# A change to a kernel

A Trainium2 kernel in raw Bass. Each change is traced through the code before it is run; then its result is given, and at the end why.

## The inputs

From the reference program:

~~~python
kernel_name = 'mk_gnn_ffn_d2_gnn_r16_2277e5'
~~~

The reference program's inputs, by name, type and shape:

~~~text
x: float32 [3125, 256]
src: int32 [100000]
dst: int32 [100000]
L0_gnn_W1: float32 [256, 256]
L0_gnn_a_src1: float32 [8, 32]
L0_gnn_a_dst1: float32 [8, 32]
L0_gnn_b1: float32 [256]
L0_gnn_W2: float32 [256, 256]
L0_gnn_a_src2: float32 [1, 256]
L0_gnn_a_dst2: float32 [1, 256]
L0_gnn_b2: float32 [256]
L0_ffn_gamma: float32 [256]
L0_ffn_beta: float32 [256]
L0_ffn_Wr: float32 [256, 8]
L0_ffn_br: float32 [8]
L0_ffn_W1: float32 [8, 256, 512]
L0_ffn_b1: float32 [8, 512]
L0_ffn_W2: float32 [8, 512, 256]
L0_ffn_b2: float32 [8, 256]
L1_gnn_Wq: float32 [256, 256]
L1_gnn_bq: float32 [256]
L1_gnn_Wk: float32 [256, 256]
L1_gnn_bk: float32 [256]
L1_gnn_Wv: float32 [256, 256]
L1_gnn_bv: float32 [256]
L1_gnn_Wp: float32 [256, 256]
L1_gnn_bp: float32 [256]
L1_gnn_ln_g: float32 [256]
L1_gnn_ln_b: float32 [256]
L1_gnn_W1: float32 [1024, 256]
L1_gnn_b1: float32 [1024]
L1_gnn_W2: float32 [256, 1024]
L1_gnn_b2: float32 [256]
L1_ffn_sW1: float32 [256, 256]
L1_ffn_sb1: float32 [256]
L1_ffn_sW2: float32 [256, 128]
L1_ffn_sb2: float32 [128]
L1_ffn_sW3: float32 [128, 256]
L1_ffn_sb3: float32 [256]
L1_ffn_eW1: float32 [4, 256, 128]
L1_ffn_eb1: float32 [4, 128]
L1_ffn_eW2: float32 [4, 128, 64]
L1_ffn_eb2: float32 [4, 64]
L1_ffn_eW3: float32 [4, 64, 256]
L1_ffn_eb3: float32 [4, 256]
L1_ffn_gW: float32 [256, 4]
L1_ffn_gb: float32 [4]
~~~

## The kernel

This version passes the check below. Parts that the changes do not touch are left out, as marked.

~~~python
from contextlib import ExitStack
import concourse.bass as bass
from concourse import mybir
P = 128
N = 3125
NT = -(-N // P)
NP = NT * P
LAST = N - (NT - 1) * P
F = 256
KF = F // P
HEADS = 8
E = 100000
EP = 125
EJ = E // EP
KEYS = 1024
CELLS = NP * NP
CH = 400
NCH = NP // CH
NB = NCH * NT
PAD = 16384000
STEPS = 1024
ST = 5
NL = NT // ST
TC = 5
TN = TC * P
TH = TN // 2
NTC = NT // TC
# ... lines 28 to 42 left out
class Core:
    def __init__(self, nc, ctx):
        self.nc, self.ctx, self.count, self.used = nc, ctx, 0, []
# ... lines 46 to 61 left out
    def sb(self, ctx, name, shape, dt=F32):
        self.count += 1
        return ctx.enter_context(self.nc.sbuf_tensor(f"{name}_{self.count}", shape, dt))
    def ps(self, ctx, name, shape, dt=F32):
        self.count += 1
        return ctx.enter_context(self.nc.psum_tensor(f"{name}_{self.count}", shape, dt))
# ... lines 68 to 76 left out
FREE_UNIT, FREE_SHIFT, FREE_MASK = 13 * BANK_PERIOD, 15, 255
SETS = 4
IN_TABLE = "made on the chip from 807 tiles and 200 blocks, never negative"
GROUP = 5
def merged(k):
    return k * (k + 1) // 2
def stage_front(core, a, g, g2, keys, count, tile):
# ... lines 84 to 90 stand in the diff
        part = core.sb(ctx, "parts", [P, 3, EJ + NT], I32)
        low = core.sb(ctx, "key_low", [P, EJ + NT])
        other = core.sb(ctx, "keys_other", [P, KEYS])
        row = core.sb(ctx, "row_number", [P, 4], I32)
        bit = core.sb(ctx, "row_bits", [P, TURNS + 1], I32)
        sign = core.sb(ctx, "row_signs", [P, TURNS + 1])
        diag = core.sb(ctx, "sign_diagonals", [P, TURNS, P])
        high = core.sb(ctx, "upper_keys", [P, 512])
        normed = g2.place[:, NT * (F + H):NT * (F + H) + 8 * F].rearrange("p (t f) -> p t f", f=F)
# ... lines 100 to 103 left out
        h = g2.place[:, 0:NT * (F + H)].rearrange("p (t f) -> p t f", f=F + H)
        ab = core.sb(ctx, "a_rows", [P, 4, F])
        wa = core.sb(ctx, "w_times_a", [P, KF, F])
        wd = core.sb(ctx, "w_dst", [P, KF, H])
        wd2 = core.sb(ctx, "w_dst_2", [P, KF, 1])
        es = core.sb(ctx, "es", [P, NT, H])
        pad = core.sb(ctx, "pad", [P, NT])
        top = core.sb(ctx, "top", [P, H])
        allm = core.sb(ctx, "greatest", [P, H])
        av = core.sb(ctx, "a_factor", [P, NT, H])
# ... lines 114 to 124 left out
        s_w, s_w2, s_wx, s_proj, s_h, s_far, s_top, s_all, s_bias, s_exp = (core.sem(n) for n in (
# ... lines 126 to 135 left out
        with nc.Block() as block:
            @block.sync
            def _(sp):
                sp.dma_start(g.wx[:, :, 0:F], a["L0_gnn_W1"].rearrange("(k p) n -> p k n", p=P)).then_inc(s_w, 16)
                for k, r in enumerate((a["L0_gnn_a_src1"], a["L0_gnn_a_dst1"])):
                    sp.dma_start(ab[:, k, :], r.rearrange("h d -> (h d)").partition_broadcast(P)).then_inc(s_w, 16)
# ... lines 142 to 145 left out
                for c in range(NTC):
                    first, whole = c * TC, TC if c < NTC - 1 else TC - 1
                    sp.dma_start(X[:, first:first + whole, :],
                                 a["x"][first * P:(first + whole) * P, :].rearrange("(t p) f -> p t f", p=P)).then_inc(s_x[c], 16)
                sp.dma_start(X[0:LAST, NT - 1, :], a["x"][(NT - 1) * P:N, :]).then_inc(s_x[NTC - 1], 16)
                sp.dma_start(g2.wx[:, :, 0:F], a["L0_gnn_W2"].rearrange("(k p) n -> p k n", p=P)).then_inc(s_w2, 16)
                for k, r in enumerate((a["L0_gnn_a_src2"], a["L0_gnn_a_dst2"])):
                    sp.dma_start(ab[:, 2 + k, :], r.rearrange("h d -> (h d)").partition_broadcast(P)).then_inc(s_w2, 16)
                sp.wait_ge(s_w, 48)
                sp.wait_ge(s_ids, 32)
                for c in range(NTC):
                    sp.wait_ge(s_x[c], 16 if c < NTC - 1 else 32)
                sp.wait_ge(s_w2, 48)
            @block.gpsimd
            def _(pool):
                nc.gpsimd.iota(row[:, 0:1], pattern=[[0, 1]], base=0, channel_multiplier=1).then_inc(s_num, 1)
                for r in range(2):
                    nc.gpsimd.iota(ids[:, r, EJ:EJ + NT], pattern=[[1, NT]], base=0, channel_multiplier=NT).then_inc(s_num, 1)
                nc.gpsimd.memset(ident[:, :], 0.0).then_inc(s_id, 1)
                pool.wait_ge(s_id, 1)
                nc.gpsimd.affine_select(out=ident[:, :], in_=ident[:, :], compare_op=ALU.not_equal, fill=1.0,
                                        base=0, pattern=[[-1, P]], channel_multiplier=1).then_inc(s_id, 1)
                nc.gpsimd.memset(pad[:, :], 0.0).then_inc(s_far, 1)
                pool.wait_ge(s_far, 1)
                nc.gpsimd.affine_select(out=pad[:, :], in_=pad[:, :], compare_op=ALU.is_ge, fill=-1e30, base=N - 1,
                                        pattern=[[-P, NT]], channel_multiplier=-1).then_inc(s_far, 1)
                nc.gpsimd.iota(count[:, :], pattern=[[1, STEPS]], base=0, channel_multiplier=0,
                               allow_small_or_imprecise_dtypes=True).then_inc(s_far, 1)
# ... lines 174 to 178 left out
            def _(act):
                def normalize(n):
                    for t in tiles_of(n):
                        nc.scalar.activation(normed[:, t % 8, :], X[:, t, :], ACT.Identity, scale=std[:, t:t + 1], bias=shift[:, t:t + 1]
                                             ).then_inc(s_norm, 1)
                def turn(n):
                    m = len(tiles_of(n)) * P
                    for k in range(KF):
                        act.wait_ge(s_flip, KF * n + k + 1)
                        nc.scalar.copy(XT[:, k, 4 * n * P:4 * n * P + m], flip[:, k, 0:m]).then_inc(s_turn, 1)
                def take_h(n):
                    for t in tiles_of(n):
                        act.wait_ge(s_proj, t + 1)
                        nc.scalar.copy(h[:, t, :], proj[:, t % 2, 0:F + H]).then_inc(s_h, 1)
                act.wait_ge(s_id, 2)
                act.wait_ge(s_sign, 1)
                for q in range(TURNS):
                    nc.scalar.activation(diag[:, q, :], ident[:, :], ACT.Copy, scale=sign[:, q:q + 1]).then_inc(s_diag, 1)
# ... lines 197 to 207 left out
                for q in range(TURNS):
# ... lines 209 to 213 left out
                    nc.scalar.copy(high[:, :], rows[:, 1, :]).then_inc(s_high, 1)
                    if q == 1:
                        act.wait_ge(s_bias, 1)
                        for j in range(H):
                            nc.scalar.activation(av[:, :, j], es[:, :, j], ACT.Exp, bias=bA[:, j:j + 1], scale=0.2).then_inc(s_exp, 1)
                            nc.scalar.activation(g.kap[:, :, j], es[:, :, j], ACT.Exp, bias=g.bias[:, j:j + 1], scale=0.8
                                                 ).then_inc(s_exp, 1)
# ... lines 221 to 264 left out
            def _(dve):
# ... lines 266 to 270 left out
                def greatest():
                    dve.wait_ge(s_h, NT)
                    dve.wait_ge(s_far, 2)
                    link(nc.vector.tensor_tensor(es[:, :, :], h[:, :, F:F + H], pad[:, :].unsqueeze(2).to_broadcast([P, NT, H]), ALU.add))
                    nc.vector.tensor_reduce(top[:, :], es[:, :, :].rearrange("p t h -> p h t"), AX.X, ALU.max).then_inc(s_top, 1)
                def biases():
                    dve.wait_ge(s_all, 1)
                    link(nc.vector.tensor_tensor(es[:, :, :], h[:, :, F:F + H], allm[:, :].unsqueeze(1).to_broadcast([P, NT, H]), ALU.min))
                    link(nc.vector.tensor_scalar(bA[:, :], allm[:, :], -0.2, BIAS_A, ALU.mult, ALU.add))
                    nc.vector.tensor_scalar(g.bias[:, :], allm[:, :], -0.8, BIAS_K, ALU.mult, ALU.add).then_inc(s_bias, 1)
                def second_src():
                    dve.wait_ge(s_w2, 48)
                    times_a(2, g2.wx, g2.wx[:, :, F], 1)
                def second_dst():
                    times_a(3, g2.wx, wd2[:, :, 0], 1)
                    link(nc.vector.tensor_copy(g2.wdb[:, :, :, :], wd2[:, :, :].unsqueeze(3).to_broadcast([P, KF, 1, P])))
                def messages(i):
                    dve.wait_ge(s_exp, 2 * H)
# ... lines 289 to 295 stand in the diff
                    elif q == 1:
                        biases()
                    elif q < 2 + H // 2:
                        messages(q - 2)
                def before_rows(q):
                    if q == 0:
# ... lines 302 to 309 left out
                link(nc.vector.tensor_scalar(row[:, 1:2], row[:, 0:1], 1, None, ALU.logical_shift_right))
                link(nc.vector.tensor_tensor(row[:, 2:3], row[:, 0:1], row[:, 1:2], ALU.bitwise_xor))
                for q in range(TURNS):
                    nc.vector.tensor_scalar(bit[:, q:q + 1], row[:, 2:3], q, 1, ALU.logical_shift_right, ALU.bitwise_and)
                link(nc.vector.tensor_scalar(bit[:, TURNS:TURNS + 1], row[:, 0:1], 1, None, ALU.bitwise_and))
                nc.vector.tensor_scalar(sign[:, :], bit[:, :], -2.0, 1.0, ALU.mult, ALU.add).then_inc(s_sign, 1)
                dve.wait_ge(s_w, 48)
                times_a(0, g.wx, g.wx[:, :, F:F + H], H)
                times_a(1, g.wx, wd[:, :, :], H)
                nc.vector.tensor_copy(g.wdb[:, :, :, :], wd[:, :, :].unsqueeze(3).to_broadcast([P, KF, H, P])).then_inc(s_wx, 1)
# ... lines 320 to 345 left out
                for k in range(1, MERGES + 1):
                    q = k - ROW_BITS - 1
                    for j in range(q, -1, -1):
                        b, out, m = (keys, other, 1 << j) if n % 2 else (other, keys, 1 << j)
                        if j == q:
                            before_columns(q)
                            for half in range(2):
                                dve.wait_ge(s_cols, 2 * q + half + 1)
                                dve.wait_ge(s_high, 3 * q + half + 1)
# ... lines 355 to 378 left out
def stage_steps(core, keys, count, tile, d_of, s_of, at_step, at_block, place):
    nc = core.nc
    G = KEYS // P
    H = STEPS // 2
# ... lines 383 to 471 left out
def stage_counts(core, d_of, s_of, at_step, at_block, place):
# ... lines 473 to 476 left out
    with ExitStack() as ctx:
# ... lines 478 to 485 left out
        acc = core.ps(ctx, "acc", [P, 8, 512])
        flat = acc[:, :, :].rearrange("p b n -> p (b n)")
        s_num, s_zero, s_hs, s_hd, s_step, s_free, s_copy, s_clr = (core.sem(n) for n in (
            "numbers_made", "zero_made", "src_hot", "dst_hot", "step_added", "bank_free", "block_copied", "dve"))
        s_out = [core.sem("group_stored") for _ in range(2)]
        with nc.Block() as block:
# ... lines 492 to 508 left out
            def _(act):
# ... lines 510 to 515 left out
                with act.Fori(0, NCH // 2) as i:
                    for v in range(2):
                        c = 2 * i + v
                        done = steps_until(c, 0)
                        for t in range(NT):
# ... lines 521 to 525 left out
                            nc.scalar.copy(out[:, m % 2, t % GROUP, :], acc[:, t % BANKS, 0:CH]).then_inc(s_copy, 1)
# ... lines 527 to 529 left out
                            nc.scalar.copy(acc[:, t % BANKS, 0:CH], zero[:, :]).then_inc(s_free, 1)
            @block.tensor
            def _(pe):
# ... lines 533 to 535 left out
                ins.then_inc(s_free, BANKS)
                nc.tensor.sem_inc(s_step, 2 * SET)
                with pe.Fori(0, STEPS // SET // SETS) as i:
                    for u in range(SETS):
# ... lines 540 to 545 left out
                        for m in range(SET):
                            g, s = m // TURN, m % TURN
                            if s == 0:
                                pe.wait_ge(s_free, (word[g] >> FREE_SHIFT) & FREE_MASK)
# ... lines 550 to 553 left out
            def _(dve):
# ... lines 555 to 557 left out
                nc.vector.tensor_copy(num4[:, :, :], num[:, 0:P].unsqueeze(2).to_broadcast([P, P, TURN])).then_inc(s_clr, 1)
                nc.vector.tensor_copy(num2[:, :, :], num[:, :].unsqueeze(2).to_broadcast([P, CH, TWO])).then_inc(s_clr, 1)
# ... lines 560 to 570 left out
def stage_edges(core, a, g, g2):
    with ExitStack() as ctx:
# ... lines 573 to 581 left out
        stage_counts(core, d_of, s_of, at_step, at_block, g2.place)
# ... lines 583 to 585 left out
def load_counts(core, sp, cbuf, s_c, s_used, per, start=0):
    nc, C = core.nc, core.C
    rows = C[0:CELLS, 0:1].rearrange("(l t p d) o -> l p t (d o)", t=ST, p=P, d=NP)
    def load(slot, part, cols):
        sp.dma_start(cbuf[:, slot, :, :], rows[part][:, :, cols]).then_inc(s_c[slot], 16)
    def round_of_two(i, parts):
        for m in parts:
            sp.wait_ge(s_used, i * 2 * per + (m + 1) * (per // NL) + start)
            n = m + 2
            load(n % 2, n % NL, bass.ds((2 * i + n // NL) * CH, CH))
    for n in range(2):
        load(n, n, slice(0, CH))
    with sp.Fori(0, NCH // 2 - 1) as i:
        round_of_two(i, range(2 * NL))
    round_of_two(NCH // 2 - 1, range(2 * NL - 2))
def wait_counts(eng, s_c, i, u, part):
    n = u * NL + part
    eng.wait_ge(s_c[n % 2], (i * NL + n // 2 + 1) * 16)
# ... lines 604 to 631 stand in the diff
         s_proj, s_h) = (
            core.sem(n) for n in (
                "bias_in", "constants_set", "relu_made", "maxima_made", "rows_made", "rho_raw", "rho_bounded", "w_made",
                "w_used", "acc_read", "inverted", "divided", "elu_part_made", "upper_made", "y_done", "bias_added", "last_done",
# ... lines 636 to 678 stand in the diff
            pool.wait_ge(s_inv, r + 1)
# ... lines 680 to 686 stand in the diff
        def divide(dve, r):
            dve.wait_ge(s_wide, (r + 1) * Q * 16)
# ... lines 689 to 713 stand in the diff
                ins = nc.tensor.matmul(slot(t), XT[:, k, t * P:(t + 1) * P], g2.wx[:, k, :], start=(k == 0), stop=(k == KF - 1))
            ins.then_inc(s_proj, 1)
# ... lines 716 to 736 stand in the diff
                sp.dma_start(bcol[:, :], b.rearrange("(k p) -> p k", p=P), allow_slow_non_contiguous=True).then_inc(s_b, 16)
                for T in range(ROUNDS * NT):
                    r, t = divmod(T, NT)
                    if T >= CR:
                        sp.wait_ge(s_w, (T - CR + 1) * W_T)
# ... lines 742 to 767 stand in the diff
            @block.scalar
# ... lines 769 to 846 stand in the diff
                last_elu(dve)
# ... lines 848 to 857 stand in the diff
    def __init__(self, core, ctx):
        self.wx = core.sb(ctx, "wx", [P, KF, F + 1])
        self.wdb = core.sb(ctx, "w_dst_columns", [P, KF, 1, P])
        place = core.sb(ctx, "weights_then_messages", [P, 24 * CH])
        self.place = place
        self.msg = place[:, 0:NT * (F + 1)].rearrange("p (t f) -> p t f", f=F + 1)
        self.elu = place[:, NT * (F + 1):NT * (F + 1) + 2 * TC * F].rearrange("p (s t f) -> p s t f", s=2, f=F)
class Routing:
    def __init__(self, core, ctx, a):
        self.gb = core.sb(ctx, "gamma_beta", [P, 2, KF])
        self.place = core.sb(ctx, "logits_values_ids", [P, 3 * NT * 8])
        self.logits, self.vals, ids = (self.place[:, i * NT * 8:(i + 1) * NT * 8].rearrange("p (t e) -> p t e", e=8) for i in range(3))
        self.ids = ids.bitcast(U32)
        self.wq = self.place[:, 0:KF * F].rearrange("p (k f) -> p k f", f=F)
        self.bq = self.place[:, KF * F:KF * F + KF]
# ... lines 873 to 876 left out
        self.before = core.sb(ctx, "lower_ones", [P, P], BF16)
        self.every = core.sb(ctx, "ones_16", [P, P], BF16)
        self.rows = core.nc.dram_tensor("normed_rows", (NP, F), F32, kind="Internal").ap()
def stage_gat_one_head(core, g, b, a, route):
    nc, XT, X, ident = core.nc, core.XT, core.X, core.ident
    WR = 6
    RAW_AT, ELU_AT, STATS_AT, NORM_AT, LOGITS_AT, TOP_AT, INDEX_AT = 4, 7, 9, 11, 21, 22, 23
    FLIP_AT, ROUTE_AT, ROW_AT, MESSAGES_AT = 8, 14, 18, 1
    NE = a["L0_ffn_Wr"].shape[1]
    msg, wdb = g.msg, g.wdb
    gb, L, vals, ids = route.gb, route.logits, route.vals, route.ids
    with ExitStack() as ctx:
        cbuf = core.sb(ctx, "counts", [P, NL, ST, TN])
        rho = core.sb(ctx, "rho", [P, 2, 2, TH])
        w = core.sb(ctx, "weights", [P, WR, TN])
        inv = core.sb(ctx, "inv", [P, TC])
        y, ey = g.elu[:, 0, :, :], g.elu[:, 1, :, :]
        kap = core.sb(ctx, "kappa", [P, NT])
        bias = core.sb(ctx, "bias_a_and_k", [P, 2])
# ... lines 896 to 899 left out
        av = core.sb(ctx, "a_factor", [P, NT])
# ... lines 901 to 909 left out
        acc = core.ps(ctx, "acc", [P, TC, 512])
        row = core.ps(ctx, "row", [P, 2, 512])
# ... lines 912 to 921 left out
        def make_row(i):
            for h in range(2):
                for k in range(KF):
                    ins = nc.tensor.matmul(row[:, h, 0:TH], wdb[:, k, 0, :], XT[:, k, i * TN + h * TH:i * TN + (h + 1) * TH],
                                           start=(k == 0), stop=(k == KF - 1))
            ins.then_inc(s_row, 1)
        def flip_group(pe, i, n):
# ... lines 929 to 931 left out
            if n and i < NTC:
                pe.wait_ge(s_exp, min(i + 2, NTC))
# ... lines 934 to 946 left out
        def elu_exp(act, i):
            for d in range(TC):
                act.wait_ge(s_raw, i * TC + d + 1)
                nc.scalar.activation(ey[:, d, :], y[:, d, :], ACT.Relu, scale=-1.0).then_inc(s_relu, 1)
            for d in range(TC):
                act.wait_ge(s_relu, i * TC + d + 1)
                nc.scalar.activation(ey[:, d, :], ey[:, d, :], ACT.Exp, scale=-1.0).then_inc(s_ey, 1)
# ... lines 954 to 956 left out
        def turn_rows(act, i):
            act.wait_ge(s_rt, 64)
            for n in range(3):
                act.wait_ge(s_flip, i * 3 + n + 1)
                for k, j, t, m in ((n, 0, 0, 4),) if n < 2 else ((0, 0, 4, 1), (1, 1, 4, 1)):
                    at = (i * TC + t) * P
                    nc.scalar.activation(XT[:, k, at:at + m * P], banks[n][:, j * P:(j + m) * P], ACT.Identity,
                                         scale=gb[:, 0, k:k + 1], bias=gb[:, 1, k:k + 1]).then_inc(s_xt, 1)
        def make_rho(act, i):
            act.wait_ge(s_row, i + 1)
            if i >= 2:
                act.wait_ge(s_w, (i - 1) * NT)
            nc.scalar.activation(rho[:, i % 2, :, :], row[:, :, 0:TH], ACT.Exp, bias=bias[:, 1:2], scale=-0.8).then_inc(s_exp, 1)
        def bound_rho(dve, i):
            dve.wait_ge(s_exp, i + 1)
            nc.vector.tensor_scalar(rho[:, i % 2, :, :], rho[:, i % 2, :, :], RHO_MAX, None, ALU.min).then_inc(s_rho, 1)
        def make_weights(dve, i, t):
# ... lines 974 to 980 left out
            if n >= WR:
                dve.wait_ge(s_used, n - WR + 1)
            nc.vector.scalar_tensor_tensor(out=w[:, n % WR, :], in0=rho[:, i % 2, :, :].rearrange("p h d -> p (h d)"),
                                           scalar=kap[:, t:t + 1], in1=cbuf[:, t // ST, t % ST, :],
                                           op0=ALU.max, op1=ALU.mult).then_inc(s_w, 1)
        def read_sums(dve, i):
            dve.wait_ge(s_used, (i + 1) * NT)
            nc.vector.reciprocal(inv[:, :], acc[:, :, F]).then_inc(s_inv, 1)
# ... lines 989 to 1033 left out
        def index(dve, i):
            for t in range(i * TC, (i + 1) * TC):
                dve.wait_ge(s_top, t + 1)
                nc.vector.max_index(ids[:, t, :], vals[:, t, :], L[:, t, :]).then_inc(s_index, 1)
# ... lines 1038 to 1178 left out
TILES = (2 * NP + 8 * (P - 1)) // P
# ... lines 1180 to 1185 left out
def stage_experts(core, a, arena, route, parked):
    nc, XT, X, ident, C = core.nc, core.XT, core.X, core.ident, core.C
# ... lines 1188 to 1193 left out
    BIAS = HM + F
    HD = 32
    place = XT[:, :, :].rearrange("p k n -> p (k n)")
# ... lines 1197 to 1202 left out
    msg = values_of(arena)
# ... lines 1204 to 1210 left out
    with ExitStack() as ctx:
        w1 = core.sb(ctx, "w_first", [P, NE * KF * HID])
        w2 = core.sb(ctx, "w_second", [P, NE * HM * F])
        bias = arena[:, 0:NE * BIAS].rearrange("p (e b) -> p e b", b=BIAS)
# ... lines 1215 to 1230 left out
        before, every, num, num16, parts, spare = route.before, route.every, route.num, route.num16, route.parts16, route.spare
        many = core.sb(ctx, "tiles_i", [P, 3, NE], I32)
        first = core.sb(ctx, "first_row", [P, 2, 5 + NE])
# ... lines 1234 to 1239 left out
        pos = core.sb(ctx, "row", [P, S2])
# ... lines 1241 to 1246 left out
        part = core.sb(ctx, "node_part", [P, 4, TILES])
        node = core.sb(ctx, "node_of_row", [P, TILES], U32)
        home = core.sb(ctx, "place_of_row", [P, TILES], U32)
# ... lines 1250 to 1279 left out
        with nc.Block() as block:
# ... lines 1281 to 1440 left out
            def _(act):
                act.wait_ge(s_pair, 1)
                nc.scalar.activation(pair[:, :, :], pair[:, :, :], ACT.Exp).then_inc(s_e, 1)
                def turn_rows(j):
# ... lines 1445 to 1447 left out
                    for k in range(KF):
                        ins = nc.scalar.activation(xt[:, j % 2, k, :], tp[:, j % 2, k * P:(k + 1) * P], ACT.Identity,
                                                   scale=gb[:, 0, k:k + 1], bias=gb[:, 1, k:k + 1])
# ... lines 1451 to 1463 left out
                def normalize(c):
# ... lines 1465 to 1467 left out
                    for j in range(TC):
                        nc.scalar.activation(normed[c % 3][:, j, :], X[:, c * TC + j, :], ACT.Identity, scale=std[:, c % 2, j:j + 1],
                                             bias=shift[:, c % 2, j:j + 1]).then_inc(s_norm, 1)
# ... lines 1471 to 1499 left out
            def _(dve):
# ... lines 1501 to 1534 left out
                for j in range(2):
                    half = slice(j * NT, (j + 1) * NT)
# ... lines 1537 to 1559 left out
                flat = bias[:, :, :].rearrange("p e b -> p (e b)")
# ... lines 1561 to 1633 left out
def stage_attention(core, a, kT, msg, tw, route):
    nc, XT = core.nc, core.XT
    D, Q = 32, 4
    ROUNDS = NCH * KF
    UNITS = ROUNDS * NT
    LAG, WR, XR, CR, SR = 3, 5, 4, 8, 3
    both_by_dve = (3, 7, 11, 15, 19, 23)
    PROJECT_AT, SUMS_AT, INVERT_AT, DIVIDE_AT = 14, 1, 8, 16
    PARTS = 64
    SPREAD = Q * CH // PARTS
# ... lines 1644 to 1654 left out
    with ExitStack() as ctx:
# ... lines 1656 to 1658 left out
        sums, den, num = rest[:, 0:2, :], rest[:, 2, :], rest[:, 3, :]
        spread = core.sb(ctx, "denominators_spread", [PARTS, SPREAD])
        den_dram = nc.dram_tensor("attention_sums", (2, ROUNDS, Q, CH), F32, kind="Internal").ap()
        cbuf = core.sb(ctx, "counts", [P, CR, CH])
        wq, bq = route.wq, route.bq
        ten = core.sb(ctx, "plus_minus_clip", [P, 2])
        acc = core.ps(ctx, "acc", [P, 2, 512])
        sc = core.ps(ctx, "scores", [P, SR, 2, 512])
        s_c = [core.sem("counts_in") for _ in range(CR)]
        s_ten, s_sc, s_read, s_ex, s_cl, s_w, s_used, s_free, s_low, s_inv, s_y = (core.sem(n) for n in (
            "clip_set", "pairs_made", "pairs_read", "bounded_exps_made", "exps_bounded", "w_made", "w_used",
            "acc_read", "sums_bounded", "inverted", "y_done"))
        s_raw, s_stack, s_spread, s_home, s_wide = (core.lasting_sem(n) for n in (
# ... lines 1672 to 1674 left out
        def columns(r):
            return slice(r // KF * CH, (r // KF + 1) * CH)
# ... lines 1677 to 1689 left out
        def score(pe, U):
# ... lines 1691 to 1695 left out
            for j in range(Q):
                part = slice(D * j, D * j + D)
# ... lines 1698 to 1909 left out
def stage_tail(core, tw, parked, out, arena):
    nc, XT, X, ident = core.nc, core.XT, core.X, core.ident
    NE, EL, RING, SLOTS = tw.experts, 8, 3, 3
# ... lines 1913 to 1915 left out
    PARTS = {("s", 1): KF}
# ... lines 1917 to 1939 left out
    with ExitStack() as ctx:
# ... lines 1941 to 1970 left out
        s_row = core.sem("row_of_ones")
# ... lines 1972 to 1977 left out
        def wait_misc(pe, n):
            if n >= 2:
                before = flips[n - 2]
# ... lines 1981 to 2013 left out
        def half(h):
            return slice(h * TH, (h + 1) * TH)
        def columns(c, h):
            return slice(c * TN + h * TH, c * TN + (h + 1) * TH)
# ... lines 2018 to 2196 left out
        with nc.Block() as block:
# ... lines 2198 to 2202 left out
            def _(sp):
# ... lines 2204 to 2209 left out
                for c in range(NTC):
                    sp.wait_ge(s_read, down_no[(NE - 1, c, TC - 1)] + 1)
                    whole = TC if c < LAST_C else TC - 1
                    first = c * TC
# ... lines 2214 to 2337 left out
def program(nc, a, out):
    with ExitStack() as ctx:
        core = Core(nc, ctx)
        core.X = core.sb(ctx, "x", [P, NT, F])
        core.XT = core.sb(ctx, "xt", [P, KF, NP])
        core.ident = core.sb(ctx, "identity", [P, P])
        core.C = nc.dram_tensor("edge_counts", (CELLS, 1), F32, kind="Internal").ap()
        with ExitStack() as c1:
            route = Routing(core, c1, a)
            with ExitStack() as c2:
                g2 = GatOneHead(core, c2)
# ... lines 2349 to 2372 left out
~~~

## The check

Each version is built for the chip and then run in the instruction-level simulator with its race detector on. The run must end, and the outputs must be finite and agree with the reference within bounds. A version can fail by a data race, a semaphore race, a deadlock, NaN or inf, wrong values, a read of memory that it has not written, or a refusal by the build. The simulator fills memory that was never written with NaN and refuses most reads of bytes that still belong to an earlier tile.

## Change 1, to the kernel above

~~~diff
--- before.py
+++ after.py
@@ -84,7 +84,7 @@
     nc, ident, X, XT = core.nc, core.ident, core.X, core.XT
     I32 = mybir.dt.int32
     TURNS = MERGES - ROW_BITS
-    H, R, D = HEADS, g.rep, F // HEADS
+    H, D = HEADS, F // HEADS
     NG = -(-NT // 4)
     with ExitStack() as ctx:
         ids = core.sb(ctx, "edge_ids", [P, 2, EJ + NT], I32)
@@ -289,7 +289,7 @@
                     two = slice(2 * i, 2 * i + 2)
                     nc.vector.tensor_tensor(g.msg[:, :, two, 0:D], h[:, :, 2 * i * D:(2 * i + 2) * D].rearrange("p t (h d) -> p t h d", h=2),
                                             av[:, :, two].unsqueeze(3).to_broadcast([P, NT, 2, D]), ALU.mult)
-                    link(nc.vector.tensor_copy(g.msg[:, :, two, D:D + R], av[:, :, two].unsqueeze(3).to_broadcast([P, NT, 2, R])))
+                    link(nc.vector.tensor_copy(g.msg[:, :, two, D], av[:, :, two]))
                 def before_columns(q):
                     if q == 0:
                         greatest()
@@ -604,28 +604,30 @@
 def stage_gat_aggregate(core, g, b, H, g2):
     nc, XT = core.nc, core.XT
     D = F // H
-    Q = 4
-    CW = 2 * CH
-    ROUNDS = NP // CW * (H // Q)
+    Q, PARTS, CP = 2, 4, 391
+    CW = PARTS * CP
+    HALVES, GROUPS = 2, H // Q
+    ROUNDS = HALVES * GROUPS
     CR, WR = 4, 2
     ROW_AT, RHO_AT, BOUND_AT = (8, 10, 12, 14), (10, 12, 14, 16), 22
-    SUMS_AT, INVERT_AT, DIVIDE_AT, ELU_AT = 0, 6, 11, 13
-    SPREAD = CW * Q // P
-    EARLY, ELU_AFTER, SLOTS = (NP - CW) // P, 12, 4
+    SUMS_AT, INVERT_AT, DIVIDE_AT, ELU_AT = 1, 6, 11, 13
+    SPREAD_OVER = 92
+    SPREAD = CW * Q // SPREAD_OVER
+    EARLY, ELU_AFTER, SLOTS = CW // P, 10, 4
     msg, kap, bias, wdb = g.msg, g.kap, g.bias, g.wdb
     rows = core.C[0:CELLS, 0:1].rearrange("(t p d) o -> t p (d o)", p=P, d=NP)
     with ExitStack() as ctx:
         cbuf = core.sb(ctx, "counts", [P, CR, CW])
         rho = core.sb(ctx, "rho", [P, 2, Q, CW])
         w = g2.place[:, 0:WR * Q * CW].rearrange("p (r q c) -> p r q c", q=Q, c=CW)
-        mx = g2.place[:, WR * Q * CW:WR * (Q + 2) * CW].rearrange("p (r q c) -> p r q c", q=2, c=CW)
-        sums = core.sb(ctx, "sums", [P, 2, CW])
+        mx = g2.place[:, WR * Q * CW:WR * (Q + 1) * CW].rearrange("p (r c) -> p r c", c=CW)
+        sums = core.sb(ctx, "sums", [P, PARTS, CP])
         den = core.sb(ctx, "denominators", [P, CW])
-        spread = core.sb(ctx, "denominators_spread", [P, SPREAD])
+        spread = core.sb(ctx, "denominators_spread", [SPREAD_OVER, SPREAD])
         y = core.sb(ctx, "y", [P, CW])
         den_dram = nc.dram_tensor("sums_of_weights", (2, ROUNDS, Q, CW), F32, kind="Internal").ap()
         bcol = core.sb(ctx, "bias_cols", [P, KF])
-        acc = core.ps(ctx, "acc", [P, 2, 2, 512])
+        acc = core.ps(ctx, "acc", [P, PARTS, 512])
         row = core.ps(ctx, "row", [P, 2, 2, 512])
         s_c = [core.sem("counts_in") for _ in range(CR)]
         (s_b, s_set, s_relu, s_mx, s_row, s_exp, s_rho, s_w, s_used, s_free, s_inv, s_div, s_elu, s_upper, s_y, s_biased, s_last,
@@ -636,43 +638,51 @@
                 "projected", "h_made"))
         s_raw, s_stack, s_spread, s_home, s_wide = (core.lasting_sem(n) for n in (
             "denominators_out", "numerators_stacked", "denominators_spread", "inverses_out", "inverses_in"))
-        W_T, MX_T, USED_T = 3, 2, 2
+        W_T, USED_T = 2, 2
         ey = den
         nkap = g.wx[:, 0, 0:NT * H].rearrange("p (t h) -> p t h", h=H)
-        def half(h):
-            return slice(h * CH, (h + 1) * CH)
+        def head(r, q):
+            return r % GROUPS * Q + q
         def columns(r):
-            return r // 2 * CW
-        def make_row(r, q):
+            return r // GROUPS * CW
+        def feature_half(r):
+            return r % GROUPS // 2
+        def home(r, q):
+            return D * (r % 2 * Q + q)
+        def in_parts(ap):
+            return ap.rearrange("p (m n) -> p m n", n=CP)
+        def make_row(r, m):
+            q, half = divmod(m, 2)
             for h in range(2):
-                first = columns(r) + h * CH
+                first = columns(r) + (2 * half + h) * CP
                 for k in range(KF):
-                    ins = nc.tensor.matmul(row[:, q % 2, h, 0:CH], wdb[:, k, r % 2 * Q + q, :], XT[:, k, first:first + CH],
+                    ins = nc.tensor.matmul(row[:, m % 2, h, 0:CP], wdb[:, k, head(r, q), :], XT[:, k, first:first + CP],
                                            start=(k == 0), stop=(k == KF - 1))
             ins.then_inc(s_row, 1)
-        def make_rho(r, q):
-            j = r % 2 * Q + q
-            nc.scalar.activation(rho[:, r % 2, q, :].rearrange("p (h n) -> p h n", h=2), row[:, q % 2, :, 0:CH], ACT.Exp,
-                                 bias=bias[:, j:j + 1], scale=-0.8).then_inc(s_exp, 1)
+        def make_rho(r, m):
+            q, half = divmod(m, 2)
+            j = head(r, q)
+            out = rho[:, r % 2, q, half * 2 * CP:(half + 1) * 2 * CP]
+            nc.scalar.activation(in_parts(out), row[:, m % 2, :, 0:CP], ACT.Exp, bias=bias[:, j:j + 1], scale=-0.8).then_inc(s_exp, 1)
         def bound_rho(r):
             nc.vector.tensor_scalar(rho[:, r % 2, :, :], rho[:, r % 2, :, :], RHO_MAX, None, ALU.min).then_inc(s_rho, 1)
         def copy_sums(act, r):
             if r:
                 act.wait_ge(s_raw, r * Q * 16)
                 act.wait_ge(s_stack, r * Q * 16)
-            for p in range(2):
-                act.wait_ge(s_used, ((r + 1) * NT - 1) * USED_T + p + 1)
-                nc.scalar.copy(sums[:, p, :].rearrange("p (h n) -> p h n", h=2), acc[:, p, :, 0:CH]).then_inc(s_free, 1)
+            for half in range(2):
+                act.wait_ge(s_used, ((r + 1) * NT - 1) * USED_T + half + 1)
+                nc.scalar.copy(sums[:, 2 * half:2 * half + 2, :], acc[:, 2 * half:2 * half + 2, 0:CP]).then_inc(s_free, 1)
         def spread_out(pool, r):
             pool.wait_ge(s_free, 2 * r + 2)
             for q in range(Q):
-                o = 64 * (q % 2) + D
-                pool.dma_start(den_dram[0, r, q:q + 1, :], sums[o:o + 1, q // 2, :]).then_inc(s_raw, 16)
-            if r:
-                pool.wait_ge(s_y, r)
+                o = 64 * q + D
+                pool.dma_start(den_dram[0, r, q:q + 1, :], sums[o:o + 1, :, :].rearrange("p m n -> p (m n)")).then_inc(s_raw, 16)
+            if r >= 2 and r % 2 == 0:
+                pool.wait_ge(s_y, r // 2)
             for q in range(Q):
-                o = 64 * (q % 2)
-                pool.dma_start(y[D * q:D * q + D, :], sums[o:o + D, q // 2, :]).then_inc(s_stack, 16)
+                pool.dma_start(y[home(r, q):home(r, q) + D, :], sums[64 * q:64 * q + D, :, :].rearrange("p m n -> p (m n)")
+                               ).then_inc(s_stack, 16)
             pool.wait_ge(s_raw, (r + 1) * Q * 16)
             pool.dma_start(spread[:, :], den_dram[0, r, :, :].rearrange("q (s n) -> (q s) n", n=SPREAD)).then_inc(s_spread, 16)
         def bring_home(pool, r):
@@ -680,7 +690,7 @@
             pool.dma_start(den_dram[1, r, :, :].rearrange("q (s n) -> (q s) n", n=SPREAD), spread[:, :]).then_inc(s_home, 16)
             pool.wait_ge(s_home, (r + 1) * 16)
             for q in range(Q):
-                pool.dma_start(den[D * q:D * q + D, :], den_dram[1, r, q, :].partition_broadcast(D)).then_inc(s_wide, 16)
+                pool.dma_start(den[home(r, q):home(r, q) + D, :], den_dram[1, r, q, :].partition_broadcast(D)).then_inc(s_wide, 16)
         def invert(dve, r):
             dve.wait_ge(s_spread, (r + 1) * 16)
             nc.vector.reciprocal(spread[:, :], spread[:, :]).then_inc(s_inv, 1)
@@ -689,25 +699,30 @@
             dve.wait_ge(s_stack, (r + 1) * Q * 16)
             nc.vector.tensor_tensor(y[:, :], y[:, :], den[:, :], ALU.mult).then_inc(s_div, 1)
         def elu_part(act, m, r):
+            group = r // 2
             if m == 0:
-                act.wait_ge(s_div, r + 1)
-                ins = nc.scalar.activation(y[:, :], y[:, :], ACT.Identity, bias=bcol[:, r % 2:r % 2 + 1])
+                act.wait_ge(s_div, group + 1)
+                ins = nc.scalar.activation(y[:, :], y[:, :], ACT.Identity, bias=bcol[:, feature_half(r):feature_half(r) + 1])
             elif m == 1:
-                act.wait_ge(s_elu, 3 * r + 1)
+                act.wait_ge(s_elu, 3 * group + 1)
                 ins = nc.scalar.activation(ey[:, :], y[:, :], ACT.Relu, scale=-1.0)
             else:
-                act.wait_ge(s_elu, 3 * r + 2)
+                act.wait_ge(s_elu, 3 * group + 2)
                 ins = nc.scalar.activation(ey[:, :], ey[:, :], ACT.Exp, scale=-1.0)
             ins.then_inc(s_elu, 1)
         def slot(t):
             return row[:, t % SLOTS // 2, t % 2, 0:F + 1]
+        def last_piece(i):
+            return slice(0, LAST_CUT) if i == 0 else slice(LAST_CUT, CW)
         def project(pe, t):
             if t == 0:
-                pe.wait_ge(s_y, ROUNDS - 2)
-                pe.wait_ge(s_exp, ROUNDS * Q)
+                pe.wait_ge(s_y, 2)
+                pe.wait_ge(s_exp, ROUNDS * PARTS)
             if t == EARLY:
-                pe.wait_ge(s_y, ROUNDS - 1)
+                pe.wait_ge(s_y, 3)
                 pe.wait_ge(s_last, 2)
+            if t == (CW + LAST_CUT) // P:
+                pe.wait_ge(s_last, 4)
             if t >= SLOTS:
                 pe.wait_ge(s_h, t - SLOTS + 1)
             for k in range(KF):
@@ -716,21 +731,28 @@
         def read_h(act, t):
             act.wait_ge(s_proj, t + 1)
             nc.scalar.copy(g2.msg[:, t, :], slot(t)).then_inc(s_h, 1)
+        LAST_CUT = 19 * P - CW
+        last_k = feature_half(ROUNDS - 1)
         def last_elu(dve):
-            r = ROUNDS - 1
-            out = XT[:, r % 2, columns(r):columns(r) + CW]
-            dve.wait_ge(s_div, ROUNDS)
-            nc.vector.tensor_scalar(y[:, :], y[:, :], bcol[:, r % 2:r % 2 + 1], None, ALU.add).then_inc(s_biased, 1)
-            dve.wait_ge(s_biased, 1)
-            nc.vector.tensor_scalar(out, y[:, :], 0.0, None, ALU.max).then_inc(s_last, 1)
-            dve.wait_ge(s_last, 1)
-            dve.wait_ge(s_elu, 3 * r + 2)
-            nc.vector.scalar_tensor_tensor(out=out, in0=ey[:, :], scalar=-1.0, in1=out, op0=ALU.add, op1=ALU.add).then_inc(s_last, 1)
-        def last_exp(act):
-            act.wait_ge(s_biased, 1)
-            nc.scalar.activation(ey[:, :], y[:, :], ACT.Relu, scale=-1.0).then_inc(s_elu, 1)
-            act.wait_ge(s_elu, 3 * ROUNDS - 2)
-            nc.scalar.activation(ey[:, :], ey[:, :], ACT.Exp, scale=-1.0).then_inc(s_elu, 1)
+            dve.wait_ge(s_div, GROUPS)
+            for i in range(2):
+                part = last_piece(i)
+                nc.vector.tensor_scalar(y[:, part], y[:, part], bcol[:, last_k:last_k + 1], None, ALU.add).then_inc(s_biased, 1)
+            for i in range(2):
+                part = last_piece(i)
+                out = XT[:, last_k, columns(ROUNDS - 1) + part.start:columns(ROUNDS - 1) + part.stop]
+                dve.wait_ge(s_biased, i + 1)
+                nc.vector.tensor_scalar(out, y[:, part], 0.0, None, ALU.max).then_inc(s_last, 1)
+                dve.wait_ge(s_last, 2 * i + 1)
+                dve.wait_ge(s_elu, 3 * (GROUPS - 1) + 2 * i + 2)
+                nc.vector.scalar_tensor_tensor(out=out, in0=ey[:, part], scalar=-1.0, in1=out, op0=ALU.add, op1=ALU.add).then_inc(s_last, 1)
+        def last_exp(act, i):
+            part = last_piece(i)
+            before = 3 * (GROUPS - 1) + 2 * i
+            act.wait_ge(s_biased, i + 1)
+            nc.scalar.activation(ey[:, part], y[:, part], ACT.Relu, scale=-1.0).then_inc(s_elu, 1)
+            act.wait_ge(s_elu, before + 1)
+            nc.scalar.activation(ey[:, part], ey[:, part], ACT.Exp, scale=-1.0).then_inc(s_elu, 1)
         with nc.Block() as block:
             @block.sync
             def _(sp):
@@ -742,26 +764,25 @@
                     sp.dma_start(cbuf[:, T % CR, :], rows[t][:, columns(r):columns(r) + CW]).then_inc(s_c[T % CR], 16)
             @block.tensor
             def _(pe):
-                for q in range(Q):
-                    if q >= 2:
-                        pe.wait_ge(s_exp, q - 1)
-                    make_row(0, q)
+                for m in range(PARTS):
+                    if m >= 2:
+                        pe.wait_ge(s_exp, m - 1)
+                    make_row(0, m)
                 for r in range(ROUNDS):
                     for t in range(NT):
                         T = r * NT + t
                         if t in ROW_AT and r + 1 < ROUNDS:
-                            q = ROW_AT.index(t)
-                            pe.wait_ge(s_exp, (r + 1) * Q + q - 1)
-                            make_row(r + 1, q)
-                        for p in range(2):
+                            m = ROW_AT.index(t)
+                            pe.wait_ge(s_exp, (r + 1) * PARTS + m - 1)
+                            make_row(r + 1, m)
+                        pe.wait_ge(s_w, (T + 1) * W_T)
+                        for half in range(2):
                             if t == 0 and r:
-                                pe.wait_ge(s_free, 2 * (r - 1) + p + 1)
-                            pe.wait_ge(s_w, T * W_T + 2 + p)
-                            for h in range(2):
-                                for o in range(2):
-                                    q = 2 * p + o
-                                    ins = nc.tensor.matmul(acc[64 * o:64 * o + 64, p, h, 0:CH], msg[:, t, r % 2 * Q + q, :],
-                                                           w[:, T % WR, q, half(h)], start=(t == 0), stop=(t == NT - 1))
+                                pe.wait_ge(s_free, 2 * (r - 1) + half + 1)
+                            for m in (2 * half, 2 * half + 1):
+                                for q in range(Q):
+                                    ins = nc.tensor.matmul(acc[64 * q:64 * q + D + 1, m, 0:CP], msg[:, t, head(r, q), :],
+                                                           w[:, T % WR, q, m * CP:(m + 1) * CP], start=(t == 0), stop=(t == NT - 1))
                             ins.then_inc(s_used, 1)
                 for t in range(NT):
                     project(pe, t)
@@ -769,78 +790,73 @@
             def _(act):
                 act.wait_ge(s_b, 16)
                 act.wait_ge(s_set, 1)
-                for q in range(Q):
-                    act.wait_ge(s_row, q + 1)
-                    make_rho(0, q)
+                for m in range(PARTS):
+                    act.wait_ge(s_row, m + 1)
+                    make_rho(0, m)
                 for r in range(ROUNDS):
                     act.wait_ge(s_rho, r + 1)
+                    j = head(r, 1)
                     for t in range(NT):
                         T = r * NT + t
                         if T >= WR:
                             act.wait_ge(s_w, (T - WR + 1) * W_T)
-                        for e in range(2):
-                            j = r % 2 * Q + 2 + e
-                            nc.scalar.activation(mx[:, T % WR, e, :], rho[:, r % 2, 2 + e, :], ACT.Relu, bias=nkap[:, t, j:j + 1]
-                                                 ).then_inc(s_relu, 1)
-                        for e in range(2):
-                            j = r % 2 * Q + 2 + e
-                            act.wait_ge(s_relu, T * MX_T + e + 1)
-                            nc.scalar.activation(mx[:, T % WR, e, :], mx[:, T % WR, e, :], ACT.Identity, bias=kap[:, t, j:j + 1]
-                                                 ).then_inc(s_mx, 1)
+                        nc.scalar.activation(mx[:, T % WR, :], rho[:, r % 2, 1, :], ACT.Relu, bias=nkap[:, t, j:j + 1]).then_inc(s_relu, 1)
+                        act.wait_ge(s_relu, T + 1)
+                        nc.scalar.activation(mx[:, T % WR, :], mx[:, T % WR, :], ACT.Identity, bias=kap[:, t, j:j + 1]).then_inc(s_mx, 1)
                         if r and t == SUMS_AT:
                             copy_sums(act, r - 1)
                         if t in RHO_AT and r + 1 < ROUNDS:
-                            q = RHO_AT.index(t)
+                            m = RHO_AT.index(t)
                             act.wait_ge(s_w, r * NT * W_T)
-                            act.wait_ge(s_row, (r + 1) * Q + q + 1)
-                            make_rho(r + 1, q)
-                        if r and 0 <= t - ELU_AT < 3:
+                            act.wait_ge(s_row, (r + 1) * PARTS + m + 1)
+                            make_rho(r + 1, m)
+                        if r and r % 2 == 0 and 0 <= t - ELU_AT < 3:
                             elu_part(act, t - ELU_AT, r - 1)
                 copy_sums(act, ROUNDS - 1)
                 for t in range(NT):
                     read_h(act, t)
                     if t == ELU_AFTER:
-                        last_exp(act)
+                        last_exp(act, 0)
+                        last_exp(act, 1)
             @block.gpsimd
             def _(pool):
                 for r in range(ROUNDS):
                     spread_out(pool, r)
                     bring_home(pool, r)
-                    if r == ROUNDS - 1:
-                        break
-                    pool.wait_ge(s_elu, 3 * r + 2)
+                    if r % 2 == 0 or r == ROUNDS - 1:
+                        continue
+                    group = r // 2
+                    first = columns(r)
+                    pool.wait_ge(s_elu, 3 * group + 2)
                     nc.gpsimd.tensor_scalar(y[:, :], y[:, :], 0.0, -1.0, ALU.max, ALU.add).then_inc(s_upper, 1)
-                    pool.wait_ge(s_upper, r + 1)
-                    pool.wait_ge(s_elu, 3 * r + 3)
-                    nc.gpsimd.tensor_tensor(XT[:, r % 2, columns(r):columns(r) + CW], y[:, :], ey[:, :], ALU.add).then_inc(s_y, 1)
-                pool.wait_ge(s_y, ROUNDS - 1)
+                    pool.wait_ge(s_upper, group + 1)
+                    pool.wait_ge(s_elu, 3 * group + 3)
+                    pool.wait_ge(s_row, min((r // GROUPS + 1) * GROUPS, ROUNDS) * PARTS)
+                    nc.gpsimd.tensor_tensor(XT[:, feature_half(r), first:first + CW], y[:, :], ey[:, :], ALU.add).then_inc(s_y, 1)
+                pool.wait_ge(s_y, GROUPS - 1)
             @block.vector
             def _(dve):
                 nc.vector.tensor_scalar(nkap[:, :, :], kap[:, :, :], -1.0, None, ALU.mult).then_inc(s_set, 1)
-                dve.wait_ge(s_exp, Q)
+                dve.wait_ge(s_exp, PARTS)
                 bound_rho(0)
                 for r in range(ROUNDS):
                     dve.wait_ge(s_rho, r + 1)
+                    j = head(r, 0)
                     for t in range(NT):
                         T = r * NT + t
                         dve.wait_ge(s_c[T % CR], (T // CR + 1) * 16)
-                        for q in range(2):
-                            j = r % 2 * Q + q
-                            if q == 0 and T >= WR:
-                                dve.wait_ge(s_used, (T - WR) * USED_T + 1)
-                            nc.vector.scalar_tensor_tensor(out=w[:, T % WR, q, :], in0=rho[:, r % 2, q, :], scalar=kap[:, t, j:j + 1],
-                                                           in1=cbuf[:, T % CR, :], op0=ALU.max, op1=ALU.mult).then_inc(s_w, 1)
                         if T >= WR:
-                            dve.wait_ge(s_used, (T - WR) * USED_T + 2)
-                        dve.wait_ge(s_mx, T * MX_T + 2)
-                        nc.vector.tensor_tensor(w[:, T % WR, 2:4, :], mx[:, T % WR, :, :],
-                                                cbuf[:, T % CR:T % CR + 1, :].to_broadcast([P, 2, CW]), ALU.mult).then_inc(s_w, 1)
+                            dve.wait_ge(s_used, (T - WR + 1) * USED_T)
+                        nc.vector.scalar_tensor_tensor(out=w[:, T % WR, 0, :], in0=rho[:, r % 2, 0, :], scalar=kap[:, t, j:j + 1],
+                                                       in1=cbuf[:, T % CR, :], op0=ALU.max, op1=ALU.mult).then_inc(s_w, 1)
+                        dve.wait_ge(s_mx, T + 1)
+                        nc.vector.tensor_tensor(w[:, T % WR, 1, :], mx[:, T % WR, :], cbuf[:, T % CR, :], ALU.mult).then_inc(s_w, 1)
                         if r and t == INVERT_AT:
                             invert(dve, r - 1)
-                        if r and t == DIVIDE_AT:
+                        if r and r % 2 == 0 and t == DIVIDE_AT:
                             divide(dve, r - 1)
                         if t == BOUND_AT and r + 1 < ROUNDS:
-                            dve.wait_ge(s_exp, (r + 2) * Q)
+                            dve.wait_ge(s_exp, (r + 2) * PARTS)
                             bound_rho(r + 1)
                 invert(dve, ROUNDS - 1)
                 divide(dve, ROUNDS - 1)
@@ -848,10 +864,9 @@
     core.stage_ends()
 class Gat:
     def __init__(self, core, ctx, H):
-        self.rep = F // H
         self.wx = core.sb(ctx, "wx", [P, KF, F + H])
         self.wdb = core.sb(ctx, "w_dst_columns", [P, KF, H, P])
-        self.msg = core.sb(ctx, "messages", [P, NT, H, 2 * self.rep])
+        self.msg = core.sb(ctx, "messages", [P, NT, H, F // H + 1])
         self.kap = core.sb(ctx, "kappa", [P, NT, H])
         self.bias = core.sb(ctx, "bias_k", [P, H])
 class GatOneHead:
~~~

### Trace

1. The diff in order.
   - stage_front drops `R`. The denominator copy writes one column, `g.msg[:, :, two, D]`.
   - stage_gat_aggregate gets Q=2, PARTS=4, CP=391, CW=1564, GROUPS=4, ROUNDS=8 and new step constants.
   - `mx`, `sums`, `spread` and `acc` are reshaped, and helpers `head`, `home` and `feature_half` are new.
   - make_row and make_rho run in four pieces per round. copy_sums, spread_out and bring_home are re-indexed.
   - ELU runs once per two rounds. last_elu and last_exp work in two pieces, and project gets new waits.
   - The sync, PE, ACT, Pool and DVE loops are re-counted with W_T=2.
   - Gat loses `rep`, and its msg becomes [P, 25, 8, 33].

2. Front copy. Output `g.msg[:, :, two, D]` and input `av[:, :, two]` are both [128, 25, 2]. Columns 0:32 and column 32 fill all 33, so every msg byte is written. No printed line reads `R` or `g.rep` afterwards.

3. Space. `w` takes 2*2*1564 = 6256 columns of `place`, and `mx` takes 6256:9384, inside 9600. PSUM is four `acc` banks and four `row` banks; 391*4 = 1564 bytes fits 2048. SBUF: counts +12224, den and y +3056 each, rho -576, sums -144, spread +36, msg -24800. The net shrinks.

4. Shapes. CW*Q = 3128 = 92*34, and 1564 = 46*34, so `(q s)` gives 92 rows of 34. Heads in rounds 0 and 1 are 0,1 and 2,3, with homes 0, 32, 64, 96. feature_half is 0, then 1 for rounds 2 and 3. All 128 rows of y and den are filled before a divide.

5. Do two halves cover the nodes? 2*1564 = 3128 ≥ 3125, but columns 3128:3200 of XT are no longer rewritten. project(24) reads 3072:3200. Those columns belong to the same XT tensor; front's turn fills up to 4*n*P+m = 3200. These are padding nodes, and iota adds ids 0..3199 as self loops, so their values meet only padding destinations. The edge list shows nothing that carries them to a real node. The padding-row input line is left out.

6. Row banks. PE piece m of round r+1 waits `s_exp >= (r+1)*4+m-1`, which includes piece m-2, the last reader of that bank pair. For r=0, m=0 the value is 3. make_rho waits `s_w >= r*50`, so DVE has finished round r-1 on that rho slot, and through `s_mx` ACT's reads of it are done. bound_rho waits (r+2)*4. This closes.

7. Weight ring. DVE at T=2 waits `s_used >= 2`, which is T=0 complete. ACT at T=2 waits `s_w >= 2`, which means mx slot 0 was read. PE at T waits 2(T+1), so both heads are ready. Counts reload T=4 waits `s_w >= 2`. At T=199 PE waits 400, exactly the total.

8. acc. msg has 33 columns, so outputs are partitions 0:33 and 64:97 in banks m. By the Trainium skill's PSUM page, a start matmul clears bits on the quadrants it writes: 0-1 for q=0, 2-3 for q=1. The two groups in a bank do not disturb each other. ACT reads banks 0,1 after the half-0 count while PE may write banks 2,3; PE's next round waits `s_free`. No bank conflict.

9. copy_sums reads `acc[:, 2*half:2*half+2, 0:CP]` over all 128 partitions. Who wrote partitions 33:63 and 97:127? No matmul of this tensor now does; formerly M=64 did. Physically, stage_counts held all eight banks and its ACT line `acc[:, t % BANKS, 0:CH]` wrote zeros over 400 columns of every partition. 391 lies inside that, if BANKS is eight; its definition is left out. So the bytes appear written and finite. The copied rows land in sums rows 33:63 and 97:127, while the DMAs take only 64q:64q+32 and row 64q+32. Values do not leak. A check on ownership could object; this stays a residual risk.

10. XT overwrite. Group 0 (r=1) writes XT half 0, columns 0:1564, yet rounds 2 and 3 still need the originals. Pool waits `s_row >= min(4,8)*4 = 16`, the rows of rounds 0 to 3. PE reaches 16 at round 2, t=14, without needing Pool's write. For r=5 the wait is 32, reached in round 6. Neither a race nor a cycle.

11. Pool chain. spread_out(2) waits `s_y >= 1`, after group 0's final read of y and ey; r=4 waits 2 and r=6 waits 3. Odd rounds write only rows 64:128, after the even round's wait. invert(1) at r=2, t=6 feeds bring_home(1); divide(1) at t=11 waits `s_wide >= 64` and `s_stack >= 64`, exactly two rounds. spread is reused only after `s_home`. ACT's copy_sums(2) at r=3, t=1 needs the round 1 DMAs, already past. Pool's group 0 needs ACT's elu at round 2, t=13..15, which waits for divide(1) at t=11 and for nothing that needs group 0's write. No deadlock.

12. Ending. s_div is 3 after r=2,4,6 and 4 after the last, matching GROUPS. s_elu is 9; last_exp gives 10, 11, then 12, 13; DVE waits 11 and 13. s_last runs 1,2,3,4. LAST_CUT = 2432-1564 = 868. project t=12 first touches column 1564 and waits `s_y >= 3` and `s_last >= 2`; t=19 starts at 2432 and waits 4. ACT issues last_exp after read_h(10), needing only project 10, so PE's stop at t=12 is released.

13. read_h writes g2.msg over `w` and `mx`. `s_proj` comes from PE after all its matmuls, and matmuls complete in order by the skill's TensorE page; PE had waited for every `s_w`, so mx reads are done too.

14. Weighing: semaphore counts, XT ordering and ring reuse all close. The riskiest new access is ACT's 128-partition read of acc; the 400-column zero copies in stage_counts make it finite and the D+1 row DMAs keep it from results. A pass is forecast, with that read as the main doubt.

Verdict before the run: it passes the check (chance of passing: 71 in 100).

### Result

The version read memory that it had not written, or went out of bounds.

~~~text
RuntimeError: Attempt to read data for psum tensor acc_133 (id: 9) accessed memory that's potentially conflicting with
  - acc_115 (line 67, 
~~~

## Trying a fix

Step 9 found it: `acc_133` is this stage's `acc`, and `acc_115`, likely `stage_counts`' tensor of the same name, still owns partitions 33:64 and 97:128. The 33-column `msg` set it off; `copy_sums` must read only 64q:64q+33, all that the DMAs use.

~~~diff
--- before.py
+++ after.py
@@ -673,5 +673,8 @@
             for half in range(2):
                 act.wait_ge(s_used, ((r + 1) * NT - 1) * USED_T + half + 1)
-                nc.scalar.copy(sums[:, 2 * half:2 * half + 2, :], acc[:, 2 * half:2 * half + 2, 0:CP]).then_inc(s_free, 1)
+                for q in range(Q):
+                    ins = nc.scalar.copy(sums[64 * q:64 * q + D + 1, 2 * half:2 * half + 2, :],
+                                         acc[64 * q:64 * q + D + 1, 2 * half:2 * half + 2, 0:CP])
+                ins.then_inc(s_free, 1)
         def spread_out(pool, r):
             pool.wait_ge(s_free, 2 * r + 2)
~~~

Both copies now read exactly the partitions that the matmuls of their head wrote, and the DMAs take no other row of `sums`. `s_free` still rises by two a round; its increment sits on the second copy and relies on ACT's queue being strict FIFO. The new risk is a detector that does not count the first copy as finished by then. The padding columns and the two-piece ending, which this error may have hidden, weigh about as much. Chance of passing: 77 in 100.

The patched version passed the check.

The run confirms the cause and shows nothing more in its way: the doubts about the padding columns and the two-piece ending did not come true. The patched version was not run on a chip. The patch cures the refused read, since ScalarE no longer reads rows that nothing here wrote. By the printed code it changes no value that the kernel uses, because the rows left out of the copies were never taken from `sums`. It gives up one full-height copy per half for two. Matmul outputs of 64 partitions for each head would also mend it.

## Why change 1 failed

The deciding rule is the check's: most reads of bytes that still belong to an earlier tile are refused, this copy's among them, whatever finite value they hold. Before the change, outputs of 64 partitions for each head gave every row of a full-height read a writer in the same tensor.

On a chip the stale rows would reach only unused rows of `sums`, because the DMAs take rows 64q to 64q+32. The code thus points to the checker alone objecting; not run on hardware.

The trace in hindsight. Step 9 reached the exact place and found "No matmul of this tensor now does", then leaned on zeros written by `stage_counts` through another `acc`. It did add that "A check on ownership could object", but left that as a residual risk. The zeros answer whether the bytes are finite, while the check asks who owns them; an earlier tensor's write is the refused case itself. The removed line `acc[64 * o:64 * o + 64, p, h, 0:CH]`, together with the old message width of `2 * self.rep` = 64, had covered every partition. Step 14 then named this refusal only as the main doubt and still forecast a pass.

Step 8 judged the same output range only for bank conflicts and cleared bits, and did not set it beside the height of the read. The surplus width was doing work: it made the full-height read legal. The patched version shortens the read instead.

To carry over. When a change narrows a matmul's output partitions, compare them with the partitions that each later read of that PSUM tensor spans; in this check, finite bytes left by an earlier tensor do not count as written.
